# A change to a kernel

A Trainium2 kernel in raw Bass for eight cores. Each change is traced through the code before it is run; then its result is given, and at the end why.

## The inputs

From the reference program:

~~~python
kernel_name = 'mk_sandwich_d2_jaxref_r8_e1bb50'
~~~

The reference program's inputs, by name, type and shape, before any split over the cores:

~~~text
L0_attn_data: float32 [2, 1024, 128]
L0_attn_W_qkv: float32 [128, 3072]
L0_attn_b_qkv: float32 [3072]
L0_attn_W_out: float32 [1024, 128]
L0_attn_b_out: float32 [128]
L0_ffn_enc_W: float32 [128, 256]
L0_ffn_enc_b: float32 [256]
L0_ffn_s2c_W: float32 [256, 64]
L0_ffn_s2c_b: float32 [64]
L0_ffn_rW1: float32 [64, 64]
L0_ffn_rb1: float32 [64]
L0_ffn_rW2: float32 [64, 8]
L0_ffn_rb2: float32 [8]
L0_ffn_We1: float32 [8, 64, 128]
L0_ffn_be1: float32 [8, 128]
L0_ffn_We2: float32 [8, 128, 64]
L0_ffn_be2: float32 [8, 64]
L0_ffn_c2s_W: float32 [64, 256]
L0_ffn_c2s_b: float32 [256]
L0_ffn_dec_W: float32 [256, 128]
L0_ffn_dec_b: float32 [128]
L0_ffn_ln_g: float32 [128]
L0_ffn_ln_b: float32 [128]
L1_attn_w_qkv: float32 [384, 128]
L1_attn_b_qkv: float32 [384]
L1_attn_w_o: float32 [128, 128]
L1_attn_b_o: float32 [128]
L1_ffn_Wr: float32 [128, 8]
L1_ffn_W1: float32 [8, 128, 512]
L1_ffn_b1: float32 [8, 512]
L1_ffn_W2: float32 [8, 512, 128]
L1_ffn_b2: float32 [8, 128]
~~~

## The kernel

This version passes the check below. Parts that the changes do not touch are left out, as marked.

~~~python
from contextlib import ExitStack
import concourse.bass as bass
from concourse import mybir
F32 = mybir.dt.float32
F32R = mybir.dt.float32r
BF16 = mybir.dt.bfloat16
I32 = mybir.dt.int32
ALU = mybir.AluOpType
ACT = mybir.ActivationFunctionType
X = mybir.AxisListType.X
CORES = 8
P = 128
EPS = 1e-5
BANK = 512
# ... lines 15 to 20 left out
OWN = 256
OWN_TILES = OWN // P
HEADS, HD = 16, 64
PAIRS = HEADS // 2
# ... lines 25 to 27 left out
UNIT_PERIODS = KEY_TILES // 2
PERIODS = 2 * UNIT_PERIODS
CHAIN = [6, 7, 4, 5, 2, 3, 0, 1]
CHAIN_FROM = CHAIN[0] * P
EXPERTS = 8
M0, H0 = 64, 256
DH1, HEADS1 = 16, 8
# ... lines 35 to 51 left out
def keep_warm(nc, m, bank, matmuls):
    for _ in range(matmuls):
        nc.tensor.matmul(bank[:, 0:BANK], m.ident_bf[:, :], m.ident_bf[:, :].unsqueeze(1).broadcast_to([P, TILES, P]),
                         start=True, stop=True)
# ... lines 56 to 96 left out
def attention(nc, m, s):
    with ExitStack() as ctx:
# ... lines 99 to 102 left out
        w_hi, w_lo = sb("w_hi", [P, 2, P], F32R), sb("w_lo", [P, 2, P], F32R)
# ... lines 104 to 135 left out
        C = [slice(0, BANK), slice(BANK, 2 * BANK)]
        QUARTERS = [slice(q * 32, q * 32 + 32) for q in range(4)]
        XG = 2
        GROUPS = ROW_TILES // XG
        WIDE = XG * P
        LAST = PAIRS - 1
# ... lines 142 to 166 left out
        def sync(sp):
# ... lines 168 to 181 left out
            rows = m.inputs["data"].rearrange("(g p t) d -> p g t d", p=P, t=XG)
            for g in range(GROUPS):
                tiles = slice(g * XG, (g + 1) * XG)
                sp.dma_start(m.x[:, tiles, :], rows[:, g, :, :]).then_inc(s["x_loaded"][g], 16)
# ... lines 186 to 206 left out
        def tensor(pe):
# ... lines 208 to 359 left out
            def beside(name):
# ... lines 361 to 367 left out
                elif what == "turn_weights":
                    pe.wait_ge(s["wo_ordered"], 1)
# ... lines 370 to 457 left out
        def scalar(act):
# ... lines 459 to 461 left out
            def root(g):
# ... lines 463 to 466 left out
            def take_x(g):
                act.wait_ge(s["data_turned"], g + 1)
                nc.scalar.copy(xT_hi[:, group_cols(g)], turned(g)).then_inc(s["data_hi"], 1)
            def take_chain(k, d):
                act.wait_ge(s["chain_turned"], k + 1)
                nc.scalar.copy(xT_hi[:, chain_cols(d)], turned_chain(d)).then_inc(s["chain_hi"], 1)
            def split_weights(st):
                act.wait_ge(s["pair_loaded"], st * 32 + 32)
                nc.scalar.copy(w_hi[:, :, :], w_raw[:, :, :]).then_inc(s["w_hi_ready"], 1)
            def split_v_weights(c):
                act.wait_ge(s["wv_loaded"][c], 16)
                nc.scalar.copy(wv_hi[:, C[c]], wv_raw[:, C[c]]).then_inc(s["wv_hi_ready"], 1)
# ... lines 479 to 485 left out
            def lead_k(name):
                _, st, c = name
                ps = got(name)
                if c == 0:
                    nc.scalar.activation(kd_hi[st % 2][:, 0:WIDE], ps[:, 0:WIDE], ACT.Identity, bias=b_qk[:, st, 1:2])
                    last = nc.scalar.copy(kd_hi[st % 2][:, WIDE:BANK], ps[:, WIDE:BANK])
                else:
                    last = nc.scalar.copy(kd_hi[st % 2][:, C[1]], ps[:, :])
                last.then_inc(s["k_lead"], 1)
            def whole(name):
# ... lines 496 to 498 left out
                elif c == 0:
                    nc.scalar.activation(whole_k[0][:, 0:WIDE], misc[:, 0:WIDE], ACT.Identity, bias=b_qk[:, st, 1:2])
                    last = nc.scalar.copy(whole_k[0][:, WIDE:BANK], misc[:, WIDE:BANK])
                else:
                    last = nc.scalar.copy(whole_k[1], misc[:, :])
                last.then_inc(s["misc_free"], 1)
            def first_v(kt):
                act.wait_ge(s["v_made"], kt + 1)
                nc.scalar.copy(v[:, kt, C[0]], scores[1][:, kt % 2, :]).then_inc(s["v_copied"], 1)
# ... lines 508 to 517 left out
            def fetch_out(half):
                act.wait_ge(s["weighed"], half * 8 + 8)
                wait(act, s["normalised"], min(half, NORMAL))
                nc.scalar.copy(raw[:, :], pv[:, :]).then_inc(s["raw_ready"], 1)
            def fetch(name):
# ... lines 523 to 529 left out
                elif what == "v":
                    nc.scalar.copy(v[:, name[1], C[1]], got(name)[:, :]).then_inc(s["misc_free"], 1)
                elif what == "row":
                    nc.scalar.copy(shift[:, :], got(name)[:, :]).then_inc(s["misc_free"], 1)
                elif what == "sum":
                    wait(act, s["sum_cols_ready"], name[1] * 64)
                    nc.scalar.copy(row_sum[:, :], got(name)[:, 0:BANK // 2]).then_inc(s["misc_free"], 1)
                elif what == "turn_weights":
                    ps = got(name)
                    nc.scalar.copy(f.qkv_T[:, :, :], ps[:, 0:3 * P].rearrange("p (c d) -> p c d", c=3))
                    nc.scalar.copy(f.wo_T[:, :], ps[:, 3 * P:4 * P]).then_inc(s["misc_free"], 1)
            act.wait_ge(s["eps_ready"], 1)
            nc.scalar.activation(inv_tok[:, 0, 0:1], m.eps[:, 0:1], ACT.Sqrt)
            root(0)
            root(1)
            take_x(0)
            root(2)
            take_x(1)
            split_weights(0)
            root(3)
# ... lines 550 to 576 left out
            for n, (first, second, early, late) in enumerate(every):
# ... lines 578 to 585 left out
                if n % PERIODS == 6 and n // PERIODS + 2 <= LAST:
                    split_weights(n // PERIODS + 2)
                if n == (LAST - 1) * PERIODS + 2:
                    act.wait_ge(s["ffn_loaded"], 16 * FFN_LOADS)
                    nc.scalar.copy(f.e1_hi[:, :, :], f.e1_raw[:, :, :])
# ... lines 591 to 596 stand in the diff
            act.wait_ge(s["mx_full"], in_mx[("token_proj", HALVES - 1)] + 1)
            for t in range(TILES):
                tok = slice(t * P, (t + 1) * P)
                last = nc.scalar.activation(scaled[:, tok], mx[:, 1, tok], ACT.Identity,
# ... lines 601 to 603 left out
        def vector(dve):
# ... lines 605 to 607 left out
            def split_weights(st):
                dve.wait_ge(s["w_hi_ready"], st + 1)
                nc.vector.tensor_tensor(w_lo[:, :, :], w_raw[:, :, :], w_hi[:, :, :].bitcast(F32), ALU.subtract
# ... lines 611 to 619 left out
            def x_normal(ch, g):
# ... lines 621 to 623 left out
                for t in range(g * XG, (g + 1) * XG):
                    last = nc.vector.tensor_scalar(xn[:, t, :], m.x[:, t, :], mv[:, t, 0:1], rstd[:, t:t + 1],
                                                   ALU.subtract, ALU.mult)
                last.then_inc(s["data_normal"], 1)
            def x_rest(g):
                dve.wait_ge(s["data_hi"], g + 1)
                nc.vector.tensor_tensor(xT_lo[:, group_cols(g)], turned(g),
                                        xT_hi[:, group_cols(g)].bitcast(F32), ALU.subtract).then_inc(s["data_lo"], 1)
            def chain_rest(k, d):
                dve.wait_ge(s["chain_hi"], k + 1)
                nc.vector.tensor_tensor(xT_lo[:, chain_cols(d)], turned_chain(d), xT_hi[:, chain_cols(d)].bitcast(F32),
                                        ALU.subtract).then_inc(s["chain_lo"], 1)
# ... lines 636 to 638 left out
            def first_maximum(i):
                kc, qt = divmod(i, TILES)
                dve.wait_ge(s["first_full"], i + 1)
                nc.vector.tensor_reduce(maxima[:, qt, :, kc], first_max(i)[:, :, :], X, ALU.max
                                        ).then_inc(s["first_free"], 1)
            def negate(half):
# ... lines 645 to 650 left out
                nc.vector.tensor_reduce(neg_max[:, :, :, 0], maxima[:, :, :, :], X, ALU.max, negate=True
                                        ).then_inc(s["neg_max_ready"], 1)
            def find_maximum(name):
                _, half, i = name
                dve.wait_ge(s["mx_full"], in_mx[name] + 1)
                nc.vector.tensor_reduce(maxima[:, i // 2, :, i % 2], mx[:, :, :], X, ALU.max
# ... lines 657 to 659 left out
            def rest_q(name):
                _, st, c = name
                dve.wait_ge(s["q_lead"], 2 * st + c + 1)
                nc.vector.scalar_tensor_tensor(out=q_lo[st % 2][:, C[c]], in0=misc[:, :], scalar=b_qk[:, st, 0:1],
                                               in1=q_hi[st % 2][:, C[c]].bitcast(F32), op0=ALU.add, op1=ALU.subtract
                                               ).then_inc(s["misc_free"], 1)
            def rest_k(name):
# ... lines 667 to 669 left out
                if c == 0:
                    nc.vector.scalar_tensor_tensor(out=lo[:, 0:WIDE], in0=misc[:, 0:WIDE], scalar=b_qk[:, st, 1:2],
                                                   in1=hi[:, 0:WIDE].bitcast(F32), op0=ALU.add, op1=ALU.subtract)
                    last = nc.vector.tensor_tensor(lo[:, WIDE:BANK], misc[:, WIDE:BANK], hi[:, WIDE:BANK].bitcast(F32),
                                                   ALU.subtract)
                else:
                    last = nc.vector.tensor_tensor(lo[:, C[1]], misc[:, :], hi[:, C[1]].bitcast(F32), ALU.subtract)
# ... lines 677 to 685 left out
            def add_projection(name):
# ... lines 687 to 695 left out
                nc.vector.tensor_tensor(y, ps, old, ALU.add).then_inc(s["misc_free"], 1)
            def add_head(half, h):
                for t in range(TILES):
                    y = m.y[:, half % 2 * TILES + t, :]
                    last = nc.vector.scalar_tensor_tensor(
                        out=y, in0=mx[:, h, t * P:(t + 1) * P],
                        scalar=inv_tok[:, half - NORMAL, 2 * t + h:2 * t + h + 1], in1=y, op0=ALU.mult, op1=ALU.add)
                return last
            def add_tokens(name):
# ... lines 705 to 711 left out
                else:
                    dve.wait_ge(s["last_scaled"], 1)
                    y = m.y[:, TILES:2 * TILES, :]
                    nc.vector.tensor_tensor(y, y, scaled[:, :].rearrange("p (t d) -> p t d", t=TILES), ALU.add
                                            ).then_inc(s["y_added"], 1)
            def fetch(name):
# ... lines 718 to 731 left out
                elif what == "bias_row":
                    nc.vector.tensor_tensor(bias_row[:, :], got(name)[0:1, 0:P], bias_in[:, :], ALU.add
# ... lines 734 to 740 left out
            def add_last_keys(kt):
                u = (HALVES - 1) * KEY_TILES + kt
                dve.wait_ge(s["exp_done"], u + 1)
                if kt == 1:
                    dve.wait_ge(s["misc_full"], in_misc[("sum", HALVES - 3)] + 1)
                wait(dve, s["last_keys"], kt - 1)
# ... lines 747 to 763 stand in the diff
                dve.wait_ge(s["mx_free"], in_mx[("token_proj", NORMAL)] + 1)
                tile_stats(nc, ch, m.n[0], first_y).then_inc(s["var"][0], 1)
                dve.wait_ge(s["var"][0], 1)
                inverse_root(nc, ch, m.n[0], TILES)
            def first_residual():
                add_residual(nc, m.n[0], first_x, first_y)
# ... lines 770 to 775 stand in the diff
            x_normal(ch, 0)
            x_normal(ch, 1)
            x_stats(ch, 2)
            x_rest(0)
# ... lines 780 to 797 left out
            for n, (first, second, early, late) in enumerate(every):
# ... lines 799 to 801 left out
                    invert((n - 7) // UNIT_PERIODS)
                for name in second:
                    fetch(name)
                if n % PERIODS == 7 and n // PERIODS + 2 <= LAST:
# ... lines 806 to 813 stand in the diff
                            add_last_keys(kt)
            first_root()
            invert_tokens(HALVES - 1)
            first_residual()
            add_tokens(("token_proj", HALVES - 1))
        def gpsimd(pool):
            nc.gpsimd.memset(m.ident[:, :], 0.0).then_inc(s["ident0"], 1)
            nc.gpsimd.memset(m.ident_bf[:, :], 0.0).then_inc(s["ident0"], 1)
            pool.wait_ge(s["ident0"], 2)
            for d in (m.ident, m.ident_bf):
# ... lines 824 to 832 left out
            def difference(d):
# ... lines 834 to 836 left out
                nc.gpsimd.tensor_tensor(xd[:, d * XG:(d + 1) * XG, :], xn[:, mine, :], xn[:, other, :], ALU.subtract
                                        ).then_inc(s["chain_normal"], 1)
            def rest_v_weights(c):
                pool.wait_ge(s["wv_hi_ready"], c + 1)
                nc.gpsimd.tensor_tensor(wv_lo[:, C[c]], wv_raw[:, C[c]], wv_hi[:, C[c]].bitcast(F32), ALU.subtract
                                        ).then_inc(s["wv_split"], 1)
            def rest(lo, all_of_it, hi, c, name):
                pool.wait_ge(s["misc_free"], in_misc[name] + 1)
                nc.gpsimd.tensor_tensor(lo[0][:, C[c]], all_of_it[c], hi[0][:, C[c]].bitcast(F32), ALU.subtract
# ... lines 846 to 848 left out
            nc.gpsimd.tensor_tensor(w_lo[:, :, :], w_raw[:, :, :], w_hi[:, :, :].bitcast(F32), ALU.subtract
# ... lines 850 to 864 left out
            def clear_buffers():
                nc.gpsimd.memset(f.e1_lo[:, :, :].bitcast(F32), 0.0)
                nc.gpsimd.memset(f.r1_lo[:, :].bitcast(F32), 0.0).then_inc(s["split"], 1)
                for p in range(2):
                    nc.gpsimd.memset(m.xn[p][:, :, P:P + 2], 1.0).then_inc(s["ones_behind"], 1)
                nc.gpsimd.memset(f.two_rows[:, :].bitcast(F32), 0.0).then_inc(s["two_rows"], 1)
                pool.wait_ge(s["two_rows"], 1)
                for row in (LEAD_ROW, REST_ROW):
                    nc.gpsimd.memset(f.two_rows[row, :].bitcast(F32), 1.0).then_inc(s["two_rows"], 1)
                pool.wait_ge(s["split"], 1)
                pool.wait_ge(s["two_rows"], 3)
# ... lines 876 to 886 left out
            def rest_ffn_weights():
                pool.wait_ge(s["w_hi"], 1)
                for lo, raw_w, hi in ((f.enc_lo[:, :], f.enc_raw[:, :], f.enc_hi[:, :]),
# ... lines 890 to 895 stand in the diff
                    clear_buffers()
                elif half == 4:
                    make_select()
                elif half == HALVES - 3:
                    rest_ffn_weights()
                for kt in range(1, KEY_TILES):
# ... lines 902 to 912 left out
                    nc.gpsimd.tensor_tensor(key_sum[half % 2][:, heads, :], old, probs[:, u % RING, heads, :], ALU.add
# ... lines 914 to 917 left out
        last = nc.vector.bn_stats(w.stats[:, t, :], tile)
    ch.link(last)
    for t in range(len(src)):
        last = nc.vector.bn_aggr(w.mv[:, t, :], w.stats[:, t, :])
    return last
def inverse_root(nc, ch, w, tiles):
    var, scaled, square, z = (a[:, 0:tiles] for a in (w.mv[:, :, 1], w.scaled_var, w.square, w.rstd))
    ch.link(nc.vector.tensor_scalar(scaled, var, EPS, ROOT_SCALE, ALU.add, ALU.mult))
    ch.link(nc.vector.tensor_scalar(z.bitcast(I32), scaled.bitcast(I32), -0.5, ROOT_SEED, ALU.mult, ALU.add))
    for step in ROOT_STEPS:
        ch.link(nc.vector.tensor_tensor(square, z, z, ALU.mult))
        ch.link(nc.vector.tensor_tensor(square, square, scaled, ALU.mult))
        ch.link(nc.vector.scalar_tensor_tensor(out=z, in0=square, scalar=step, in1=z, op0=ALU.subtract, op1=ALU.mult))
def add_residual(nc, w, x, src):
    for t, tile in enumerate(src):
        last = nc.vector.scalar_tensor_tensor(out=x[t], in0=tile, scalar=w.rstd[:, t:t + 1], in1=x[t],
                                              op0=ALU.mult, op1=ALU.add)
# ... lines 935 to 938 left out
class Norms:
    def __init__(self, nc, eng, s, half, eps, chain=None):
        self.nc, self.eng, self.eps, self.chain, self.done = nc, eng, eps, chain, 0
        self.s = {name: s[name][half] for name in ("var", "root", "factors")}
# ... lines 943 to 949 left out
    def root(self, w, tiles):
        self.done += 1
        self.eng.wait_ge(self.s["var"], self.done)
        self.nc.scalar.activation(w.rstd[:, 0:tiles], w.mv[:, 0:tiles, 1], ACT.Sqrt, bias=self.eps[:, 0:1]
                                  ).then_inc(self.s["root"], 1)
    def inverse(self, w, tiles):
        self.done += 1
        self.eng.wait_ge(self.s["root"], self.done)
# ... lines 958 to 965 left out
    def apply(self, w, src, out, tiles):
        for t in tiles:
            last = self.nc.vector.tensor_scalar(out[t], src[t], w.mv[:, t, 0:1], w.rstd[:, t:t + 1],
                                                ALU.subtract, ALU.mult)
# ... lines 970 to 977 left out
def pick_two(nc, ch, t, logits, bias, rank, weights_wanted, weights_ready, after=None):
# ... lines 979 to 982 left out
    ranks = rank[:, :].unsqueeze(1).broadcast_to(shape)
    if bias is None:
        ch.link(nc.vector.tensor_copy(t.logit[:, :, :], logits))
    else:
        ch.link(nc.vector.tensor_tensor(t.logit[:, :, :], logits, bias[:, :].unsqueeze(1).broadcast_to(shape), ALU.add))
    def choose(values, best, chosen):
        ch.link(nc.vector.tensor_reduce(best[:, :], values, X, ALU.max))
        ch.link(nc.vector.tensor_tensor(t.score[:, :, :], values, wide(best), ALU.is_equal))
        ch.link(nc.vector.tensor_tensor(t.score[:, :, :], t.score[:, :, :], ranks, ALU.mult))
        ch.link(nc.vector.tensor_reduce(t.first[:, :], t.score[:, :, :], X, ALU.max))
# ... lines 993 to 997 left out
    nc.vector.tensor_tensor(t.gap[:, :], t.best1[:, :], t.best2[:, :], ALU.subtract).then_inc(weights_wanted, 1)
# ... lines 999 to 1022 left out
    w.dec_b, w.ln_g, w.ln_b = sb("dec_b", [P, P]), sb("ln_g", [P, P]), sb("ln_b", [P, P])
    w.qkv_raw, w.wo = sb("qkv_raw", [P, 3, P]), sb("wo", [P, P])
# ... lines 1025 to 1031 left out
    w.wo_ordered, w.same_head = sb("wo_ordered", [P, P]), sb("same_head", [P, HEADS1])
    w.rank = sb("rank", [P, EXPERTS])
    w.dec_bias, w.two_rows = sb("dec_bias", [M0, P], F32R), sb("two_rows", [M0, P], F32R)
# ... lines 1035 to 1044 left out
LEAD_ROW, REST_ROW = slice(0, 1), slice(32, 33)
BELOW = P // 4
def load_ffn_weights(sp, m, s, turn, turns):
    w, i = m.ffn, m.inputs
    loads = [(w.enc_raw[:, :], i["enc_W"]), (w.s2c[:, :, :], i["s2c_W"].rearrange("(c p) n -> p c n", p=P))]
    for half in range(2):
        rows = slice(half * M0, (half + 1) * M0)
        loads += [(w.r1_raw[rows, :], i["rW1"]), (w.e1_raw[rows, :, :], i["We1"].rearrange("e m h -> m e h")),
                  (w.c2s[rows, :], i["c2s_W"])]
    loads += [(w.r2[:, :], i["rW2"]), (w.e2[:, :, :], i["We2"].rearrange("e h m -> h e m")),
# ... lines 1055 to 1060 left out
              (w.dec_b[:, :], i["dec_b"].partition_broadcast(P)), (w.ln_g[:, :], i["ln_g"].partition_broadcast(P)),
              (w.ln_b[:, :], i["ln_b"].partition_broadcast(P)),
              (w.qkv_raw[:, :, :], i["w_qkv1"].rearrange("(c p) d -> p c d", p=P)), (w.wo[:, :], i["w_o1"]),
# ... lines 1064 to 1066 left out
    assert len(loads) == FFN_LOADS
    for dst, src in loads[turn::turns]:
        sp.dma_start(dst, src).then_inc(s["ffn_loaded"], 16)
FFN_LOADS = 29
PAIRS0 = EXPERTS // 2
def behind_attention(nc, m, s):
    with ExitStack() as ctx:
# ... lines 1074 to 1078 left out
        qkv_T, wo_T, same_head, rank = w.qkv_T, w.wo_T, w.same_head, w.rank
        dec_bias, two_rows, select, xn = w.dec_bias, w.two_rows, w.select, m.xn
# ... lines 1081 to 1083 left out
        spikes = [sb(f"spikes_half{p}", [P, 2, BANK]) for p in R2]
        cont = [sb(f"cont_half{p}", [P, BANK], F32R) for p in R2]
        router = [sb(f"router_half{p}", [M0, BANK]) for p in R2]
# ... lines 1087 to 1096 left out
        vk, mix = sb("vk", [P, P]), sb("mix", [P, P])
        xT2, qT = sb("xT2", [P, OWN]), sb("qT", [P, OWN])
# ... lines 1099 to 1103 left out
        post1, part1 = post[1][:, 0:OWN_TILES, :], post[1][:, OWN_TILES:2 * OWN_TILES, :]
# ... lines 1105 to 1109 left out
        A, B, C, D = ([ctx.enter_context(nc.psum_tensor(f"{name}_half{p}", [P, BANK], F32)) for p in R2]
# ... lines 1111 to 1128 left out
        def sync(sp):
# ... lines 1130 to 1135 left out
            sp.wait_ge(s["x_out"], 1)
            sp.dma_start(m.out_tiles, m.x[:, 0:OWN_TILES, :]).then_inc(s["stored"], 16)
            sp.wait_ge(s["stored"], 16)
# ... lines 1139 to 1144 stand in the diff
                pool.wait_ge(s["w1_loaded"][e], 16)
                nc.gpsimd.tensor_copy(w1_hi[:, e, :], w1_raw[:, e, :]).then_inc(s["w1_hi"], 1)
                pool.wait_ge(s["w1_hi"], e + 1)
                nc.gpsimd.tensor_tensor(w1_lo[:, e, :], w1_raw[:, e, :], w1_hi[:, e, :].bitcast(F32), ALU.subtract
                                        ).then_inc(s["w1_split"], 1)
            for k in range(1, PAIRS0):
                pool.wait_ge(s["gated"], k + 1)
                wait(pool, s["mixed"], k - 1)
                nc.gpsimd.tensor_tensor(mixed[0][:, :], mixed[0][:, :], weighed[k % 2][:, :], ALU.add
                                        ).then_inc(s["mixed"], 1)
        def tensor(pe):
            def turn(out, src, tiles):
                for t in tiles:
                    last = nc.tensor.transpose(out[:, t * P:(t + 1) * P], src[:, t, 0:P], m.ident[:, :])
                return last
            def turn_x(p):
                pe.wait_ge(s["xn_vector"], p + 1)
                pe.wait_ge(s["xn_scalar"], p + 1)
                turn(A[p], xn[p], range(TILES)).then_inc(s["x_turned"], 1)
            def encode(p):
                pe.wait_ge(s["xT_lo"], p + 1)
                pe.wait_ge(s["split"], 2)
# ... lines 1167 to 1172 left out
            def condense(p):
                for j in R2:
                    pe.wait_ge(s["spikes"], 2 * p + j + 1)
                    last = nc.tensor.matmul(D[p][0:M0, :], w.s2c[:, j, :], spikes[p][:, j, :], start=j == 0, stop=j == 1)
                last.then_inc(s["condensed"], 1)
            def route(p):
                pe.wait_ge(s["cont_lo"], p + 1)
                pe.wait_ge(s["split"], 3)
                nc.tensor.matmul(A[p][0:M0, :], r1_hi[:, :], cont[p][:, :], start=True, stop=False)
                nc.tensor.matmul(A[p][0:M0, :], r1_lo[:, :], cont[p][:, :], start=False, stop=True
                                 ).then_inc(s["routed"], 1)
            def gate(p):
                pe.wait_ge(s["router"], p + 1)
                for t in range(TILES):
                    last = nc.tensor.matmul(logits0[:, p * TILES + t, :], router[p][:, t * P:(t + 1) * P], w.r2[:, :],
                                            start=True, stop=True)
                last.then_inc(s["logits"], 1)
            def expert_hidden(p, e):
                wait(pe, s["hidden"][e % 2], p * PAIRS0 + (e - len(HID[0])) // 2 + 1 if p == 0 else PAIRS0 + e // 2)
                pe.wait_ge(s["split"], 4)
# ... lines 1193 to 1196 left out
            def turn_gates(p):
                pe.wait_ge(s["gates"], 1)
                wait(pe, s["gates_lo"], p)
                for t in range(TILES):
                    last = nc.tensor.transpose(GATES[0:EXPERTS, t * P:(t + 1) * P], g0.gates[:, p * TILES + t, :],
                                               m.ident[:, :])
                last.then_inc(s["gates_turned"], 1)
# ... lines 1204 to 1224 left out
            def spread(p):
                pe.wait_ge(s["mixed"], (p + 1) * (PAIRS0 - 1))
                for j in R2:
                    pe.wait_ge(s["hidden"][j], 2 * PAIRS0)
                for j, out in enumerate((C[p], D[p])):
                    nc.tensor.matmul(out[:, :], w.c2s[:, j * P:(j + 1) * P], mixed[p][:, :], start=True, stop=True
                                     ).then_inc(s["spread"], 1)
            def decode(p):
# ... lines 1233 to 1235 left out
                pe.wait_ge(s["dec_bias"], 1)
                pe.wait_ge(s["two_rows"], 3)
                bias = dec_bias[:, :].unsqueeze(1).broadcast_to([M0, TILES, P])
                nc.tensor.matmul(A[p][:, :], two_rows[:, :], bias, start=True, stop=False)
                pe.wait_ge(s["spikes2"], 2 * p + 2)
                for t in range(TILES):
                    tok = slice(t * P, (t + 1) * P)
                    for j in R2:
                        last = nc.tensor.matmul(A[p][:, tok], spikes[p][:, j, tok], w.dec[:, j, :],
                                                start=False, stop=j == 1 and t == TILES - 1)
                last.then_inc(s["decode_sum"], 1)
            def add_gram(p):
                pe.wait_ge(s["xn_vector"], 2 + p + 1)
# ... lines 1249 to 1253 left out
            def own_queries():
                turn(C[0], xn[0], range(OWN_TILES)).then_inc(s["x2_turned"], 1)
                pe.wait_ge(s["xT2"], 1)
                nc.tensor.matmul(D[0][:, 0:OWN], qkv_T[:, 0, :], xT2[:, :], start=True, stop=True).then_inc(s["q_sum"], 1)
            def linear():
                bk, bv = w.kv_rows[:, 0:P], w.kv_rows[:, P:2 * P]
                rows = D[1][0:1, 0:2 * P]
                pe.wait_ge(s["gram"], 1)
                nc.tensor.matmul(rows[:, 0:P], gram[:, P:P + 1], m.ident[:, :], start=True, stop=True)
                nc.tensor.matmul(rows[:, P:2 * P], gram[:, P:P + 1], qkv_T[:, 1, :], start=True, stop=False)
                nc.tensor.matmul(rows[:, P:2 * P], row_n[:, :], bk, start=False, stop=True).then_inc(s["rows_made"], 1)
                nc.tensor.matmul(C[1][:, 0:P], gram[:, 0:P], qkv_T[:, 1, :], start=True, stop=False)
                keep_warm(nc, m, C[0], 1)
                pe.wait_ge(s["rows"], 1)
                nc.tensor.matmul(C[1][:, 0:P], row_s[:, 0:P], bk, start=False, stop=True).then_inc(s["gk_made"], 1)
                nc.tensor.matmul(A[1][:, 0:P], bv, row_s[:, P:2 * P], start=True, stop=False)
                keep_warm(nc, m, C[0], 1)
                pe.wait_ge(s["gk"], 1)
                nc.tensor.matmul(A[1][:, 0:P], qkv_T[:, 2, :], mix_in[:, :], start=False, stop=True
                                 ).then_inc(s["vk_made"], 1)
                keep_warm(nc, m, C[0], 1)
                pe.wait_ge(s["vk"], 1)
                nc.tensor.matmul(C[1][:, P:2 * P], vk[:, :], wo_T[:, :], start=True, stop=True).then_inc(s["mix_made"], 1)
                keep_warm(nc, m, C[0], 1)
                pe.wait_ge(s["qT"], 1)
                pe.wait_ge(s["mix"], 1)
                for t in range(OWN_TILES):
                    last = nc.tensor.matmul(A[0][:, t * P:(t + 1) * P], qT[:, t * P:(t + 1) * P], mix[:, :],
# ... lines 1282 to 1291 left out
            def turn_own_gates():
                pe.wait_ge(s["gates1"], 1)
                for t in range(OWN_TILES):
                    last = nc.tensor.transpose(A[1][0:EXPERTS, t * P:(t + 1) * P], g1.gates[:, t, :], m.ident[:, :])
# ... lines 1296 to 1312 left out
            def own_out(k):
                e, c = k // HC, k % HC
                pe.wait_ge(s["hidden1"], k + 1)
                if c == 0:
                    wait(pe, s["part1"], e - 1)
# ... lines 1318 to 1323 left out
            keep_warm(nc, m, D[0], 7)
            pe.wait_ge(s["var"][1], 1)
            keep_warm(nc, m, D[0], 5)
            pe.wait_ge(s["residual"], 2)
            keep_warm(nc, m, D[0], 6)
            pe.wait_ge(s["root"][1], 2)
            keep_warm(nc, m, D[0], 4)
            turn_x(0)
            keep_warm(nc, m, D[0], 2)
# ... lines 1333 to 1338 left out
                expert_hidden(0, p)
            gate(0)
            expert_hidden(0, 2)
            gate(1)
# ... lines 1343 to 1350 stand in the diff
            expert_out(0, 3)
            turn_gates(1)
            for e in range(EXPERTS):
                expert_hidden(1, e)
# ... lines 1355 to 1358 left out
            gate_rows(1, 0)
            gate_rows(1, 1)
            expert_out(1, 2)
            gate_rows(1, 2)
            expert_out(1, 3)
            gate_rows(1, 3)
            spread(0)
            decode(0)
            spread(1)
            decode(1)
# ... lines 1369 to 1374 stand in the diff
            keep_warm(nc, m, C[0], 9)
            for p in R2:
                add_gram(p)
            own_queries()
            linear()
            keep_warm(nc, m, C[0], 7)
            pe.wait_ge(s["root"][0], 4)
            keep_warm(nc, m, C[0], 7)
            pe.wait_ge(s["root"][0], 5)
            keep_warm(nc, m, C[0], 3)
            turn_own()
            keep_warm(nc, m, C[0], 4)
# ... lines 1387 to 1399 left out
        def scalar(act):
# ... lines 1401 to 1404 left out
            def encode(p):
                for j, ps in enumerate((B[p], C[p])):
                    act.wait_ge(s["encoded"], 2 * p + j + 1)
                    nc.scalar.activation(spikes[p][:, j, :], ps[:, :], ACT.Sigmoid, bias=w.enc_b[:, j:j + 1]
                                         ).then_inc(s["spikes"], 1)
# ... lines 1410 to 1413 left out
            def route(p):
                act.wait_ge(s["routed"], p + 1)
                nc.scalar.activation(router[p][:, :], A[p][0:M0, :], ACT.Tanh, bias=w.r1_b[:, 0:1]
                                     ).then_inc(s["router"], 1)
# ... lines 1418 to 1425 left out
            def leading_gates(p):
                act.wait_ge(s["gates_turned"], p + 1)
                nc.scalar.copy(gates_hi[p], GATES[0:EXPERTS, :]).then_inc(s["gates_hi"], 1)
# ... lines 1429 to 1433 left out
            def spread(p):
                for j, ps in enumerate((C[p], D[p])):
                    act.wait_ge(s["spread"], 2 * p + j + 1)
                    nc.scalar.activation(spikes[p][:, j, :], ps[:, :], ACT.Sigmoid, bias=w.c2s_b[:, j:j + 1]
                                         ).then_inc(s["spikes2"], 1)
# ... lines 1439 to 1441 left out
            norms[1].root(n[1], TILES)
            norms[0].root(n[0], TILES)
            norms[1].root(n[1], TILES)
            for p in R2:
                apply_half(p, list_of(half(m.x, p)), list_of(xn[p])).then_inc(s["xn_scalar"], 1)
            for p in R2:
                act.wait_ge(s["x_turned"], p + 1)
                nc.scalar.copy(xT_hi[p][:, :], A[p][:, :]).then_inc(s["xT_hi"], 1)
# ... lines 1450 to 1452 left out
            for e in range(EXPERTS):
                if e == WEIGH_AT:
# ... lines 1455 to 1459 left out
            leading_gates(1)
            for e in range(0, EXPERTS, 2):
                relu(1, e)
            for k in range(PAIRS0):
                take_outs(1, k)
            spread(0)
            decode(0)
            spread(1)
            decode(1)
            norms[0].done += 1
            norms[0].root(n[0], TILES)
            norms[1].root(n[1], TILES)
            norms[1].root(n[1], TILES)
            norms[0].root(n[0], TILES)
            norms[1].root(n[1], TILES)
# ... lines 1475 to 1477 left out
            nc.scalar.copy(xT2[:, :], C[0][:, 0:OWN]).then_inc(s["xT2"], 1)
            act.wait_ge(s["q_sum"], 1)
            nc.scalar.activation(qT[:, :], D[0][:, 0:OWN], ACT.Identity, bias=w.q_b[:, 0:1]).then_inc(s["qT"], 1)
            act.wait_ge(s["rows_made"], 1)
            nc.scalar.copy(row_s[:, :], D[1][0:1, 0:2 * P]).then_inc(s["rows"], 1)
            for _ in range(2):
                norms[0].root(n[0], OWN_TILES)
            nc.scalar.activation(n[1].rstd[:, 0:1], m.eps[:, 0:1], ACT.Gelu)
            act.wait_ge(s["x1_turned"], 1)
            nc.scalar.copy(x1T_hi[:, :], A[1][:, 0:OWN]).then_inc(s["x1T_hi"], 1)
            for k in range(STEPS1):
# ... lines 1489 to 1493 left out
                if k == 6:
                    act.wait_ge(s["gap1"], 1)
                    nc.scalar.activation(g1.gap[:, :], g1.gap[:, :], ACT.Tanh, scale=0.5).then_inc(s["tanh1"], 1)
                if k == 9:
                    act.wait_ge(s["gates1_turned"], 1)
                    nc.scalar.copy(gates1_T, A[1][0:EXPERTS, 0:OWN]).then_inc(s["gates1_T"], 1)
            norms[0].root(n[0], OWN_TILES)
        def vector(dve):
# ... lines 1502 to 1511 left out
            def residual(p, src, which):
# ... lines 1513 to 1516 left out
                last.then_inc(s["residual"], 1)
                dve.wait_ge(s["residual"], 2 * which + p + 1)
            def x_stats(p):
                norms[p].stats(n[p], list_of(half(m.x, p)))
            def x_apply(p):
                apply_half(p, list_of(half(m.x, p)), list_of(xn[p])).then_inc(s["xn_vector"], 1)
            def split_x(p):
                dve.wait_ge(s["xT_hi"], p + 1)
                nc.vector.tensor_tensor(xT_lo[p][:, :], A[p][:, :], xT_hi[p][:, :].bitcast(F32), ALU.subtract
                                        ).then_inc(s["xT_lo"], 1)
            def condense(p):
                dve.wait_ge(s["cont_hi"], p + 1)
                nc.vector.scalar_tensor_tensor(out=cont[p][M0:P, :], in0=D[p][0:M0, :], scalar=w.s2c_b[:, 0:1],
                                               in1=cont[p][0:M0, :].bitcast(F32), op0=ALU.add, op1=ALU.subtract
                                               ).then_inc(s["cont_lo"], 1)
            def find_gates():
                dve.wait_ge(s["logits"], 2)
                pick_two(nc, ch, g0, logits0, w.r2_b, rank, s["gap"], s["weights"]).then_inc(s["gates"], 1)
            def split_gates(p):
                dve.wait_ge(s["gates_hi"], p + 1)
                nc.vector.tensor_tensor(gates_lo[p], GATES[0:EXPERTS, :], gates_hi[p].bitcast(F32), ALU.subtract
                                        ).then_inc(s["gates_lo"], 1)
            def weigh(p, k):
# ... lines 1540 to 1545 left out
                if p == 1 and k > 0:
                    dve.wait_ge(s["gated"], n + 1)
                    wait(dve, s["mixed"], PAIRS0 - 1 + k - 1)
                    nc.vector.tensor_tensor(mixed[1][:, :], mixed[1][:, :], weighed[i][:, :], ALU.add
                                            ).then_inc(s["mixed"], 1)
            def relu(p, e):
                dve.wait_ge(s["hidden_sum"], p * EXPERTS + e + 1)
                nc.vector.tensor_scalar(hidden[p][:, e, :], HID[p][e % len(HID[p])][:, :], w.e1_b[:, e:e + 1], 0.0, ALU.add, ALU.max
# ... lines 1554 to 1557 left out
            def centre_decoded(p):
                dve.wait_ge(s["var"][p], norms[p].measured)
                for t in range(TILES):
                    last = nc.vector.scalar_tensor_tensor(out=post[p][:, t, :], in0=decoded[p][:, t, :],
                                                          scalar=n[p].mv[:, t, 0:1], in1=w.ln_g[:, :],
                                                          op0=ALU.subtract, op1=ALU.mult)
                ch.link(last)
            def finish_norm(p):
                for t in range(TILES):
                    last = nc.vector.scalar_tensor_tensor(out=post[p][:, t, :], in0=post[p][:, t, :],
                                                          scalar=n[p].rstd[:, t:t + 1], in1=w.ln_b[:, :],
                                                          op0=ALU.mult, op1=ALU.add)
# ... lines 1570 to 1572 left out
            def add_ffn(p):
                residual(p, list_of(post[p]), 1)
            dve.wait_ge(s["y_added"], 3)
            y_stats(1)
            dve.wait_ge(s["residual"], 1)
            x_stats(0)
            residual(1, list_of(half(m.y, 1)), 0)
            x_stats(1)
            dve.wait_ge(s["ones_behind"], 2)
# ... lines 1582 to 1588 stand in the diff
            split_gates(1)
            for k in range(1, PAIRS0):
                relu(1, 2 * k - 1)
                weigh(0, k)
# ... lines 1593 to 1604 left out
            again_stats(1)
            add_ffn(0)
            x_stats(0)
            add_ffn(1)
# ... lines 1609 to 1619 stand in the diff
                                    ).then_inc(s["vk"], 1)
            dve.wait_ge(s["mix_made"], 1)
            nc.vector.tensor_copy(mix[:, :], C[1][:, P:2 * P]).then_inc(s["mix"], 1)
            own = m.x[:, 0:OWN_TILES, :]
            dve.wait_ge(s["attended"], 1)
            ch.link(nc.vector.tensor_tensor(post1[:, :, :], by_tile(A[0], OWN_TILES), over_tiles(w.bo, OWN_TILES), ALU.add))
# ... lines 1626 to 1628 left out
            ch.link(nc.vector.tensor_tensor(own, own, xn1[:, :, :], ALU.add))
# ... lines 1630 to 1633 left out
            nc.vector.tensor_tensor(x1T_lo[:, :], A[1][:, 0:OWN], x1T_hi[:, :].bitcast(F32), ALU.subtract
# ... lines 1635 to 1637 left out
            def halves_of_tanh():
                nc.vector.tensor_scalar(g1.weight1[:, :], g1.gap[:, :], 0.5, 0.5, ALU.mult, ALU.add)
                ch.link(nc.vector.tensor_scalar(g1.weight2[:, :], g1.gap[:, :], -0.5, 0.5, ALU.mult, ALU.add))
            pick_two(nc, ch, g1, logits1, None, rank, s["gap1"], s["tanh1"], halves_of_tanh).then_inc(s["gates1"], 1)
            dve.wait_ge(s["gates1"], 1)
            for e in range(EXPERTS):
                gate = g1.gates[:, :, e:e + 1].broadcast_to([P, OWN_TILES, P])
                dve.wait_ge(s["eout1"], (e + 1) * HC)
                nc.vector.tensor_tensor(part1[:, :, :], by_tile(EOUT1[e % 2], OWN_TILES), gate, ALU.mult
                                        ).then_inc(s["part1"], 1)
                dve.wait_ge(s["part1"], e + 1)
                if e == 0:
                    dve.wait_ge(s["bias1"], 1)
                if e == EXPERTS // 2:
                    for t in range(OWN_TILES):
                        nc.vector.tensor_scalar(own[:, t, :], own[:, t, :], own_shift[:, 0, t:t + 1],
                                                own_shift[:, 1, t:t + 1], ALU.add, ALU.add)
                old = by_tile(B[1], OWN_TILES) if e == 0 else mixed1[:, :, :]
                ch.link(nc.vector.tensor_tensor(mixed1[:, :, :], old, part1[:, :, :], ALU.add))
            norms[0].stats(n[0], list_of(mixed1, OWN_TILES))
            norms[0].factors(n[0], OWN_TILES)
# ... lines 1659 to 1665 stand in the diff
          "L0_ffn_dec_W", "L0_ffn_dec_b", "L0_ffn_ln_g", "L0_ffn_ln_b",
          "L1_attn_w_qkv", "L1_attn_b_qkv", "L1_attn_w_o", "L1_attn_b_o",
          "L1_ffn_Wr", "L1_ffn_W1", "L1_ffn_b1", "L1_ffn_W2", "L1_ffn_b2"]
SHORT = ["data", "W_qkv", "b_qkv", "W_out", "b_out_row", "enc_W", "enc_b", "s2c_W", "s2c_b", "rW1", "rb1", "rW2", "rb2",
         "We1", "be1", "We2", "be2", "c2s_W", "c2s_b", "dec_W", "dec_b", "ln_g", "ln_b",
# ... lines 1671 to 1673 left out
data_turned data_var eps_ready exp_done ffn_loaded filled first_free first_full first_ka first_lo ident0 ident_ready
inv_stored inv_sum_ready inverted k_lead ka_ready keys_added last_inverted last_keys last_scaled misc_free misc_full
mx_free mx_full neg_max_ready normalised pair_loaded q_lead raw_ready scores_ready sum_cols_ready v_copied v_made
# ... lines 1677 to 1683 stand in the diff
SEMAPHORE_LISTS = {"x_loaded": 4, "wv_loaded": 2, "var": 2, "root": 2, "factors": 2, "hidden": 2,
                   "w1_loaded": EXPERTS}
def build(nc, inputs, out):
# ... lines 1687 to 1689 left out
    with ExitStack() as ctx:
# ... lines 1691 to 1697 left out
        m.ident, m.ident_bf = sb("ident", [P, P]), sb("ident_bf", [P, P], BF16)
# ... lines 1699 to 1723 left out
def kernel(**inputs):
# ... lines 1725 to 1736 left out
    data = np.asarray(inputs["L0_attn_data"])
# ... lines 1738 to 1740 left out
    for core in range(CORES):
# ... lines 1742 to 1745 left out
    rows = [r.results[core]["out_dram"] for core in range(CORES)]
    return np.concatenate(rows).reshape(batches, length, P)
~~~

## The check

Each version is built for the chip and then run in the instruction-level simulator with its race detector on. The run must end, and the outputs must be finite and agree with the reference within bounds. A version can fail by a data race, a semaphore race, a deadlock, NaN or inf, wrong values, a read of memory that it has not written, or a refusal by the build. The simulator fills memory that was never written with NaN and refuses most reads of bytes that still belong to an earlier tile.

## Change 1, to the kernel above

~~~diff
--- before.py
+++ after.py
@@ -591,6 +591,8 @@
                 elif n == (LAST - 1) * PERIODS + 3:
                     nc.scalar.copy(f.enc_hi[:, :], f.enc_raw[:, :])
                     nc.scalar.copy(f.r1_hi[:, :], f.r1_raw[:, :])
+                    nc.scalar.copy(f.wo_ordered[:, :].rearrange("p (d h) -> p d h", h=HEADS1),
+                                   f.wo[:, :].rearrange("p (h d) -> p d h", h=HEADS1)).then_inc(s["wo_ordered"], 1)
                     nc.scalar.copy(f.dec_bias[:, :], f.dec_b[0:M0, :]).then_inc(s["w_hi"], 1)
             fetch_out(HALVES - 1)
             act.wait_ge(s["last_inverted"], 2)
@@ -747,17 +749,6 @@
                 total = key_sum[(HALVES - 1) % 2][:, 1, :]
                 old = probs[:, (u - 1) % RING, 1, :] if kt == 1 else total
                 nc.vector.tensor_tensor(total, old, probs[:, u % RING, 1, :], ALU.add).then_inc(s["last_keys"], 1)
-            def prepare_small():
-                dve.wait_ge(s["ffn_loaded"], 16 * FFN_LOADS)
-                dve.wait_ge(s["w_hi"], 1)
-                nc.vector.tensor_copy(f.wo_ordered[:, :].rearrange("p (d h) -> p d h", h=HEADS1),
-                                      f.wo[:, :].rearrange("p (h d) -> p d h", h=HEADS1)).then_inc(s["wo_ordered"], 1)
-                nc.vector.tensor_tensor(f.dec_bias[REST_ROW, :], f.dec_b[REST_ROW, :],
-                                        f.dec_bias[REST_ROW, :].bitcast(F32), ALU.subtract).then_inc(s["dec_bias"], 1)
-                for e in range(EXPERTS):
-                    nc.vector.memset(f.rank[:, e:e + 1], float(EXPERTS - e))
-                nc.vector.tensor_reduce(f.same_head[:, :], m.ident[:, :].rearrange("p (d h) -> p h d", h=HEADS1), X,
-                                        ALU.add).then_inc(s["same_head"], 1)
             first_x = [m.x[:, t, :] for t in range(TILES)]
             first_y = [m.y[:, t, :] for t in range(TILES)]
             def first_root():
@@ -770,6 +761,9 @@
                 own_shifts(nc, m.n[0], m.own_shift[:, 0, :]).then_inc(s["residual"], 1)
             nc.vector.memset(m.eps[:, :], EPS).then_inc(s["eps_ready"], 1)
             nc.vector.memset(m.ones[:, :], 1.0)
+            for e in range(EXPERTS):
+                last = nc.vector.memset(f.rank[:, e:e + 1], float(EXPERTS - e))
+            last.then_inc(s["ranked"], 1)
             ch = Chain(dve, s["data_dve"])
             x_stats(ch, 0)
             x_stats(ch, 1)
@@ -806,8 +800,6 @@
                     split_weights(n // PERIODS + 2)
                 for name in early + late:
                     fetch(name)
-                if n == LAST * PERIODS + 1:
-                    prepare_small()
                 if n >= (HALVES - 1) * UNIT_PERIODS:
                     for kt in (2 * n % KEY_TILES, 2 * n % KEY_TILES + 1):
                         if kt > 0:
@@ -890,6 +882,10 @@
                                       (f.r1_lo[0:M0, :], f.r1_raw[0:M0, :], f.r1_hi[0:M0, :]),
                                       (f.e1_lo[0:M0, :, :], f.e1_raw[0:M0, :, :], f.e1_hi[0:M0, :, :])):
                     nc.gpsimd.tensor_tensor(lo, raw_w, hi.bitcast(F32), ALU.subtract).then_inc(s["split"], 1)
+                pool.wait_ge(s["split"], 4)
+                nc.gpsimd.tensor_tensor(f.dec_bias[REST_ROW, :], f.dec_b[REST_ROW, :],
+                                        f.dec_bias[REST_ROW, :].bitcast(F32), ALU.subtract).then_inc(s["dec_bias"], 1)
+                pool.wait_ge(s["dec_bias"], 1)
             for half in range(HALVES):
                 heads = slice(0, 1 if half == HALVES - 1 else 2)
                 if half == 2:
@@ -1139,6 +1135,7 @@
         def gpsimd(pool):
             pool.wait_ge(s["y_added"], 3)
             nc.gpsimd.memset(row_n[:, :], float(TOKENS))
+            pool.wait_ge(s["xn_vector"], 2)
             for e in range(EXPERTS):
                 if e == EXPERTS // 2:
                     pool.wait_ge(s["gates"], 1)
@@ -1343,8 +1340,8 @@
             for e in range(3, EXPERTS):
                 expert_hidden(0, e)
             expert_out(0, 0)
+            turn_gates(0)
             expert_out(0, 1)
-            turn_gates(0)
             expert_out(0, 2)
             gate_rows(0, 0)
             gate_rows(0, 1)
@@ -1369,6 +1366,8 @@
             keep_warm(nc, m, C[0], 16)
             pe.wait_ge(s["root"][0], 2)
             keep_warm(nc, m, C[0], 12)
+            pe.wait_ge(s["root"][1], 4)
+            keep_warm(nc, m, C[0], 5)
             pe.wait_ge(s["residual"], 3)
             keep_warm(nc, m, C[0], 9)
             pe.wait_ge(s["root"][0], 3)
@@ -1582,7 +1581,7 @@
             for stage in (x_apply, split_x, condense):
                 for p in R2:
                     stage(p)
-            dve.wait_ge(s["same_head"], 1)
+            dve.wait_ge(s["ranked"], 1)
             find_gates()
             split_gates(0)
             weigh(0, 0)
@@ -1609,11 +1608,14 @@
             x_stats(1)
             x_apply(0)
             x_apply(1)
+            nc.vector.tensor_reduce(same_head[:, :], m.ident[:, :].rearrange("p (d h) -> p h d", h=HEADS1), X, ALU.add
+                                    ).then_inc(s["same_head"], 1)
             dve.wait_ge(s["gram_sum"], 2)
             nc.vector.tensor_copy(gram[:, 0:P + 1], B[0][:, 0:P + 1]).then_inc(s["gram"], 1)
             dve.wait_ge(s["gk_made"], 1)
             nc.vector.tensor_copy(mix_in[:, :], C[1][:, 0:P]).then_inc(s["gk"], 1)
             dve.wait_ge(s["vk_made"], 1)
+            dve.wait_ge(s["same_head"], 1)
             nc.vector.tensor_tensor(vk[:, :].rearrange("p (d h) -> p d h", h=HEADS1),
                                     A[1][:, 0:P].rearrange("p (d h) -> p d h", h=HEADS1),
                                     same_head[:, :].unsqueeze(1).broadcast_to([P, DH1, HEADS1]), ALU.mult
@@ -1659,7 +1661,7 @@
             ch.link(norms[0].apply(n[0], list_of(mixed1, OWN_TILES), list_of(final, OWN_TILES), range(OWN_TILES)))
             nc.vector.tensor_tensor(own, own, final[:, :, :], ALU.add).then_inc(s["x_out"], 1)
         return Parts(sync, tensor, scalar, vector, gpsimd)
-WEIGH_AT = 6
+WEIGH_AT = 5
 INPUTS = ["L0_attn_data", "L0_attn_W_qkv", "L0_attn_b_qkv", "L0_attn_W_out", "L0_attn_b_out",
           "L0_ffn_enc_W", "L0_ffn_enc_b", "L0_ffn_s2c_W", "L0_ffn_s2c_b", "L0_ffn_rW1", "L0_ffn_rb1", "L0_ffn_rW2",
           "L0_ffn_rb2", "L0_ffn_We1", "L0_ffn_be1", "L0_ffn_We2", "L0_ffn_be2", "L0_ffn_c2s_W", "L0_ffn_c2s_b",
@@ -1677,7 +1679,7 @@
 w_hi_ready w_out_loaded w_split weighed wv_hi_ready wv_split y_added expert_out gate_rows gates_hi gates_lo hidden_sum outs select gated attended
 bias1 condensed cont_hi cont_lo dec_bias decode_sum decoded encoded eout1 ffn_dve gap gap1 gates gates1 gates1_T
 gates1_turned gates_turned gk gk_made gram gram_sum hidden1 hidden1_sum logits logits1 mix mix_made mixed ones_behind
-part1 residual q_sum qT routed router same_head rows rows_made spikes spikes2 split spread stored tanh1 two_rows vk vk_made
+part1 residual q_sum qT ranked routed router same_head rows rows_made spikes spikes2 split spread stored tanh1 two_rows vk vk_made
 w1_hi w1_split w2_loaded w_hi weights wo_ordered x1T x1T_hi x1T_lo x1_turned x2_turned xT2
 xT_hi xT_lo x_out x_turned xn1 xn_scalar xn_vector
 """.split()
~~~

### Trace

1. Hunks, in order.
 - ACT, `n == (LAST-1)*PERIODS+3`: adds a copy `f.wo` to `f.wo_ordered`, inc `wo_ordered`.
 - DVE: `prepare_small` removed (waits on `ffn_loaded` and `w_hi`; writes of wo_ordered, dec_bias row 32, rank, same_head).
 - DVE start: eight memsets of `f.rank`, the last increments the new `ranked`.
 - DVE loop: the call at `LAST*PERIODS+1` removed.
 - Pool `rest_ffn_weights`: wait `split` 4, subtract on `dec_bias[REST_ROW]`, inc and wait `dec_bias`.
 - Pool, second part: wait `xn_vector` 2.
 - PE: `turn_gates(0)` moves ahead of `expert_out(0, 1)`; bank `GATES`.
 - PE: wait `root[1]` 4 and five warm matmuls on `C[0]`.
 - DVE: `ranked` replaces `same_head` before `find_gates`.
 - DVE: reduce into `same_head` after the second `x_apply(1)`, waited before `vk`.
 - `WEIGH_AT` 6 to 5.
 - `ranked` is added to the semaphore names.

2. ACT copy. Is `f.wo` loaded? One trip earlier, at `(LAST-1)*PERIODS+2` = 50 (PAIRS 8, LAST 7, PERIODS 8 from the `half * 8 + 8` count), ACT runs `act.wait_ge(s["ffn_loaded"], 16 * FFN_LOADS)`, the total of all 29 loads, so no partial count can satisfy it. Trip 51 follows on the same queue. The view `p (h d) -> p d h` with h=8 gives [128,16,8] on both sides; fp32 SBUF to SBUF is legal on ACT. One increment, one producer. PE's `pe.wait_ge(s["wo_ordered"], 1)` is now met from trip 51 instead of 57. PE also turns `qkv_raw`; its ordering after the load came through DVE's wait and now comes through ACT's. Closed.

3. Waits that left with `prepare_small`. DVE no longer waits directly for `ffn_loaded`. Later DVE reads of loaded data include `w.s2c_b` in `condense(p)`, behind `dve.wait_ge(s["cont_hi"], p + 1)`, whose printed wait sits before it; the earlier `split_x` waits `xT_hi`, incremented by ACT after its own wait on the 29 loads. So `r2_b`, `e1_b`, `ln_g`, `ln_b` are all behind the loads through ACT. `y_stats` and `x_apply` read m.x and m.y, not those tensors. Closed.

4. Rank. Values 8.0 down to 1.0, as before. The `ranked` increment is on the eighth memset only; the Trainium skill's VectorE page says a same-engine read after write needs a semaphore. `dve.wait_ge(s["ranked"], 1)` stands before `find_gates`, and VectorE's queue is strict FIFO, so the seven earlier memsets are ahead of the one that signals, with all of the attention between. Could `f.rank` hold another tensor this early? Pool clears `f.e1_lo` of the same `f` during attention, and `w.rank` is made beside it; the enclosing lifetime is in lines left out, but nothing printed puts another tensor there. The second `pick_two` reads the same rank with no later writer. `ranked` is in the name list, and counts 1 once.

5. dec_bias on Pool. `split`: clear_buffers at half 2 gives 1; the loop over enc, r1, e1 gives 2, 3, 4. `pool.wait_ge(s["split"], 4)` is reachable and is fed only by completed Pool work. ACT's `dec_bias` copy carries `w_hi`, and Pool waits `w_hi` at the top of the function, so rows 0 to 63 hold the leading part. `dec_b` is loaded because `w_hi` follows ACT's load wait. The operands are `[32:33, 128]` in SBUF, no PSUM, starting in the same partition; output F32R with a bitcast input, as in the w_lo subtraction on Pool. Row 32 becomes dec_b minus its leading part; row 0 stays leading. `two_rows` has ones in rows 0 and 32, zeros elsewhere, so the decode product is lead plus rest. PE waits `dec_bias` 1 and that wait also implies ACT's copy. Closed.
 Does Pool's wait on `w_hi` form a cycle at half 13? It was already there; ACT reaches trip 51, and half 13 begins at trip 52. The new ACT copy waits for nothing.

6. Pool wait on `xn_vector` 2. `x_apply(0)` and `x_apply(1)` are the first stage of the DVE loop, ahead of `split_x`. Their inputs are residuals, stats and roots; `ones_behind` came from the attention part. None needs `w1_split`. No cycle.

7. `WEIGH_AT` 5. ACT at e=5 handles the gap after relus 0 to 4. The gap needs `logits` 2, so PE's `gate(1)`, issued before `expert_hidden(0, 3)`. `gate(1)` waits `router` 2, which comes from the route, not from trip 5. `expert_hidden(0, 2)` needs at most hidden[0] of 1, from trip 0. DVE's `pick_two` then waits `weights` and gives `gates`. No cycle at 5.

8. `turn_gates(0)` earlier. It waits `gates` 1 and, with p=0, nothing from `gates_lo`. Chain: DVE `gates`, ACT weights at e=5, `gap`, PE `gate(1)`; none of these sits behind `turn_gates(0)` on PE. Experts 3 to 7 are already issued, so ACT finishes relus 5 to 7. `leading_gates(0)` waits `gates_turned` 1 in either order.
 Is the bank free? `gates` covers relus 0 to 4 now, where it covered 0 to 5. The parity of the formula `(e - len(HID[0])) // 2 + 1` suggests an even bank count. If `GATES` were the bank of expert 5, that relu might still be reading. The assignments of `GATES` and `HID`, and the waits of `expert_out`, are in lines left out. With `expert_out(0, 0)` still ahead, its waits may cover more. Nothing printed shows a clash; the question stays open.

9. PE wait `root[1]` 4. ACT calls norms[1].root twice at the start (PE already waits for 2), then twice after the decodes before `norms[0].root` the third time, giving 3 and 4, and a fifth afterwards. The fourth is fed by DVE's `again_stats(1)`, which stands before `add_ffn(0)`, the source of `residual` 3 that PE waits for next. So the order is consistent. The warm matmuls write `C[0]`, already warmed 16, 12 and 9 times around this point; ACT's `spread(0)` read of it was awaited through `spikes2` in `decode(0)`. Closed.

10. same_head. `m.ident` viewed [P,8,16] reduces over d to [P,8]; ident's Pool writes are long ordered before DVE by the transposes. The reduce increments to 1 and `dve.wait_ge(s["same_head"], 1)` precedes the vk product. No earlier reader is printed: `find_gates` needed only rank. ident is only read beside it by PE.

11. Weighing. Every moved producer has its signal before its first reader, with counts 4 (`split`), 1 (`dec_bias`), 1 (`ranked`), 4 (`root[1]`) reachable. The riskiest access is PE's earlier write of `GATES`, with the gap trip also moved; the printed closing line is `pe.wait_ge(s["gates"], 1)`, which covers ACT up to relu 4, and the rest hangs on unseen bank names. The riskiest new reader otherwise is Pool's dec_bias row, closed by `pool.wait_ge(s["w_hi"], 1)`. The forecast is a pass, with a PSUM race as the leftover risk.

Verdict before the run: it passes the check (chance of passing: 80 in 100).

### Result

The version passed the check. It also gave the right result on a Trainium2 chip.

## Why change 1 passed

A near version failed with a data race:

~~~text
RaceCondition: Serialization hazard (Pool instruction with Q7 core 0 reading SBUF partitions 32-47 then Pool instruction with Q7 core 2 reading SBUF partitions 32-47): the earlier instruction is Pool instruction #141 and engine Pool is only synchronized with Pool instructions through #140 when the current instruction issues; two Q7 cores both reading, or both writing, the same 16 SBUF partitions at the same time can corrupt data and hang the Pool engine (seen on trn2 hardware). Make the Pool engine wait for the earlier instruction's completion before it issues the current one.
Earlier instruction:
[cut]
~~~

From that version to this one:

~~~diff
--- before.py
+++ after.py
@@ -886,4 +886,5 @@
                 nc.gpsimd.tensor_tensor(f.dec_bias[REST_ROW, :], f.dec_b[REST_ROW, :],
                                         f.dec_bias[REST_ROW, :].bitcast(F32), ALU.subtract).then_inc(s["dec_bias"], 1)
+                pool.wait_ge(s["dec_bias"], 1)
             for half in range(HALVES):
                 heads = slice(0, 1 if half == HALVES - 1 else 2)
@@ -1360,6 +1361,6 @@
             gate_rows(1, 3)
             spread(0)
+            decode(0)
             spread(1)
-            decode(0)
             decode(1)
             keep_warm(nc, m, C[0], 16)
@@ -1462,6 +1463,6 @@
                 take_outs(1, k)
             spread(0)
+            decode(0)
             spread(1)
-            decode(0)
             decode(1)
             norms[0].done += 1
~~~

The easiest place to break is the small subtract on row 32 that moved to Pool. Settled fact: in a Pool compute instruction the Q7 cores are counted from the operand's start partition. For `f.dec_bias[REST_ROW, :]`, core 0 therefore works at partition 32. A full-height instruction starting at partition 0 gives partitions 32-47 to core 2. The GPSIMD page adds that consecutive Pool instructions are no barrier between cores.

Both sides are guarded. Before it, `pool.wait_ge(s["split"], 4)` completes the `e1_lo` subtraction, whose 64 rows put core 2 on partitions 32-47. After it, `pool.wait_ge(s["dec_bias"], 1)` completes the row before the next Pool work, the `key_sum` addition. `dec_bias` has this one increment, so the wait is exact.

The near version lacks only that second wait among the lines that bear on Pool. Its message names core 0 reading partitions 32-47, then core 2 reading the same, with Pool synchronised only through #140 while #141 is the earlier instruction. That fits #141 being the row subtract and #140 the last `split` subtraction. The later instruction is likely the `key_sum` addition; its text is cut. The `decode(0)` and `spread(1)` reordering touches no Pool instruction.

The trace in hindsight. The forecast was right, but step 5, which should have decided it, closed `dec_bias` on data order, operand legality and counts only. It called `split` 4 reachable and never asked which Q7 core reads partition 32, or what `pool.wait_ge(s["dec_bias"], 1)` protects. Step 11 likewise offers `pool.wait_ge(s["w_hi"], 1)` as the closing line for that row; it orders the ACT copy, while the cores are kept apart by the `split` and `dec_bias` waits. No count or quoted number proved wrong. Step 8 left the `GATES` bank open on unprinted assignments, and step 4 the lifetime of `f.rank`; the clean simulator run shows neither clash there. The chip result was right too.

To carry over. When a Pool compute instruction starting at a partition other than 0 is added, map its Q7 cores from that start and compare them with the Pool instructions just before and after; where different cores read the same 16 partitions, look for a Pool wait on the earlier one's completion.
